# A change to a kernel

A Trainium2 kernel in raw Bass. Each change is traced through the code before it is run; then its result is given, and at the end why.

## The inputs

From the reference program:

~~~python
kernel_name = 'mk_xattn_seq_d1_seqx_r2_e184a8'
~~~

The reference program's inputs, by name, type and shape:

~~~text
x: float32 [2, 2048, 640]
ctx_2048: float32 [2, 154, 1024]
L0_xattn_Wq: float32 [640, 640]
L0_xattn_Wk: float32 [640, 1024]
L0_xattn_Wv: float32 [640, 1024]
L0_xattn_Wk_ip: float32 [640, 1024]
L0_xattn_Wv_ip: float32 [640, 1024]
L0_xattn_Wo: float32 [640, 640]
L0_xattn_bo: float32 [640]
~~~

## The kernel

This version passes the check below.

~~~python
from contextlib import ExitStack
import numpy as np
import concourse.bass as bass
from concourse import mybir
ACT = mybir.ActivationFunctionType
ALU = mybir.AluOpType
AXIS = mybir.AxisListType
F32 = mybir.dt.float32
F32R = mybir.dt.float32r
P = 128
BATCHES, SEQ, C, CTX_C = 2, 2048, 640, 1024
HEADS, KEYS, BRANCHES = 20, 77, 2
D = C // HEADS
SCALE = float(np.float32(1.0) / np.sqrt(np.float32(D)))
GROUP = P // D
GROUPS = C // P
CTX_CHUNKS = CTX_C // P
N = 256
SUB = N // P
TILES = BATCHES * SEQ // N
STEPS = TILES // BATCHES
UNITS = TILES * GROUPS
BLK = GROUP * KEYS
SHIFT_ROW = 3 * D
STACK = SHIFT_ROW + BRANCHES
MAXES = SUB * BRANCHES
A_ITEMS = MAXES + 1
SPREAD_LAG = 5
OUT_LAG = 10
HALF = D // 2
PIECES = [(0, 1), (1, 2), (2, 4), (4, 6), (6, 8)]
DMA = 16
class Unit:
    def __init__(self, t, c):
        carry, c = divmod(c, GROUPS * BATCHES)
        self.t, self.c = t + carry, c
        self.batch, self.g = divmod(c, GROUPS)
        self.slot = c % 2
        self.fixed = isinstance(self.t, int)
    def plus(self, k):
        return Unit(self.t, self.c + k)
    def tile_plus(self, k):
        return Unit(self.t, self.c - self.g + k * GROUPS)
    def number(self, scale=1, plus=0):
        return self.t * (GROUPS * BATCHES * scale) + (self.c * scale + plus)
    def tile(self, scale=1, plus=0):
        return self.t * (BATCHES * scale) + (self.batch * scale + plus)
    def uses_of_slot(self, scale=1):
        return self.t * (GROUPS * BATCHES // 2 * scale) + (self.c // 2 + 1) * scale
    def exists(self):
        return not self.fixed or 0 <= self.t < STEPS
def wait(eng, sem, value):
    if not isinstance(value, int) or value > 0:
        eng.wait_ge(sem, value)
def build(nc, x_d, ctx_d, wq_d, wk_d, wv_d, wo_d, bo_d, out_d):
    with ExitStack() as stack:
        def sbuf(name, shape, dt=F32, scope=stack):
            return scope.enter_context(nc.sbuf_tensor(name, shape, dt))
        def psum(name):
            return stack.enter_context(nc.psum_tensor(name, [P, 512], F32))
        def sem(name):
            return stack.enter_context(nc.semaphore(name))
        wq_hi = sbuf("wq_hi", [P, GROUPS, C], F32R)
        wo_hi = sbuf("wo_hi", [P, GROUPS, C], F32R)
        with ExitStack() as raw:
            wq_raw = sbuf("wq_raw", [P, GROUPS, C], scope=raw)
            wo_raw = sbuf("wo_raw", [P, GROUPS, C], scope=raw)
        wq_lo = sbuf("wq_lo", [P, GROUPS, C], F32R)
        wo_lo = sbuf("wo_lo", [P, GROUPS, C], F32R)
        k_stack = sbuf("k_stack", [P, BRANCHES, HEADS, BATCHES, KEYS], F32R)
        k_diag = sbuf("k_diag", [P, BRANCHES, GROUPS, BATCHES, GROUP, KEYS], F32R)
        v = sbuf("v", [P, BRANCHES, BATCHES, C])
        bo = sbuf("bo", [P, GROUPS])
        ident = sbuf("ident", [P, P])
        sum_first = sbuf("sum_first", [P, D])
        sum_one = sbuf("sum_one", [P, 2 * D])
        low_rows = sbuf("low_rows", [P, 1])
        spread = sbuf("spread", [P, BRANCHES * GROUPS, GROUP, D], F32R)
        x_raw = sbuf("x_raw", [P, GROUPS, N])
        x_hi = sbuf("x_hi", [P, BATCHES, GROUPS, N], F32R)
        x_lo = sbuf("x_lo", [P, BATCHES, GROUPS, N], F32R)
        q_hi = sbuf("q_hi", [P, 2, N], F32R)
        q_stack = sbuf("q_stack", [P, 2, GROUP, N], F32R)
        row_max = sbuf("row_max", [P, 2, SUB, BRANCHES * GROUP])
        max_rows = sbuf("max_rows", [BRANCHES * GROUP, 2, N], F32R)
        with ExitStack() as before:
            stage = [sbuf(f"stage{i}", [P, CTX_CHUNKS * C], scope=before) for i in range(BRANCHES)]
            ctx = sbuf("ctx", [P, CTX_CHUNKS, BRANCHES, BATCHES, KEYS], scope=before)
        probs = sbuf("probs", [P, GROUP, BRANCHES * N])
        scaled = sbuf("scaled", [P, 2, BRANCHES * N])
        attn_hi = sbuf("attn_hi", [P, BATCHES, GROUPS, N], F32R)
        pv_sb = sbuf("pv_sb", [P, GROUPS, BRANCHES * N])
        attn_lo = sbuf("attn_lo", [P, BATCHES, GROUPS, N], F32R)
        res = sbuf("res", [P, GROUPS, N])
        inv = sbuf("inv", [P, N])
        inv_hi = sbuf("inv_hi", [P, N], F32R)
        inv_parts = sbuf("inv_parts", [P, N], F32R)
        y = sbuf("y", [P, 2, N])
        v_chan = [stage[0][:, (GROUP + 2) * BRANCHES * N + br * GROUPS * BATCHES * KEYS:][:, 0:GROUPS * BATCHES * KEYS]
                  .rearrange("p (g n) -> p g n", g=GROUPS) for br in range(BRANCHES)]
        q_ps = psum("q_ps")
        x_ps = psum("x_ps")
        a_ps = [psum("a_ps0"), psum("a_ps1")]
        b_ps = [psum("b_ps0"), psum("b_ps1")]
        pv_ps = psum("pv_ps")
        sum_ps = psum("sum_ps")
        x_loaded = sem("x_loaded")
        wq_loaded, wo_loaded = sem("wq_loaded"), sem("wo_loaded")
        bo_loaded = sem("bo_loaded")
        ctx_loaded = [sem(f"ctx_loaded{n}") for n in range(len(PIECES))]
        wk_loaded = [[sem(f"wk_loaded{br}_{n}") for n in range(len(PIECES))] for br in range(BRANCHES)]
        wv_loaded = [[sem(f"wv_loaded{br}_{n}") for n in range(len(PIECES))] for br in range(BRANCHES)]
        wq_hi_done, wq_lo_done = sem("wq_hi_done"), sem("wq_lo_done")
        wo_hi_done, wo_lo_done = sem("wo_hi_done"), sem("wo_lo_done")
        zeroed = sem("zeroed")
        consts = sem("consts")
        low_rows_done = sem("low_rows_done")
        shift_done = sem("shift_done")
        k_acc = sem("k_acc")
        k_hi_done = sem("k_hi_done")
        k_lo_done = sem("k_lo_done")
        k_copied = [sem(f"k_copied{n}") for n in range(2)]
        v_acc = sem("v_acc")
        v_kept = [sem(f"v_kept{n}") for n in range(2)]
        v_turned = sem("v_turned")
        v_done = [sem(f"v_done{n}") for n in range(2)]
        v_zeroed = sem("v_zeroed")
        probs_zeroed = sem("probs_zeroed")
        x_hi_done, x_lo_done = sem("x_hi_done"), sem("x_lo_done")
        q_acc = sem("q_acc")
        q_hi_done = sem("q_hi_done")
        q_top_done = sem("q_top_done")
        q_low_done = sem("q_low_done")
        q_third = [sem(f"q_third{s}") for s in range(2)]
        a_ready, a_drained = sem("a_ready"), sem("a_drained")
        max_in = [sem(f"max_in{s}") for s in range(2)]
        b_ready, b_drained = sem("b_ready"), sem("b_drained")
        pv_ready = sem("pv_ready")
        pv_drained = sem("pv_drained")
        inv_done = sem("inv_done")
        sums_kept = sem("sums_kept")
        inv_spread = sem("inv_spread")
        out_ready = sem("out_ready")
        scaled_done = sem("scaled_done")
        y_done = sem("y_done")
        y_added = sem("y_added")
        last_added = sem("last_added")
        attn_done = sem("attn_done")
        attn_hi_done, attn_lo_done = sem("attn_hi_done"), sem("attn_lo_done")
        res_loaded = [sem(f"res_loaded{m}") for m in range(GROUPS)]
        stored = sem("stored")
        INV_STEPS = 3
        K_ITEMS = BRANCHES * GROUPS
        k_banks = [a_ps, b_ps]
        v_banks = [[pv_ps, sum_ps], b_ps]
        turn_banks = [x_ps, pv_ps, sum_ps]
        def group_cols(g):
            return slice(g // 2 * BATCHES * KEYS, (g // 2 + 1) * BATCHES * KEYS)
        LAST = Unit(STEPS - 1, GROUPS)
        last_spread = [sum_ps, pv_ps]
        last_out = [*a_ps, *b_ps, q_ps]
        LAST_CHUNKS = [LAST.plus(m) for m in range(-GROUPS, GROUPS)]
        def last_place(c):
            return x_raw[:, c.g, :] if c.number() >= LAST.number() else res[:, c.g, :]
        block = stack.enter_context(nc.Block())
        def stages(emit):
            def pair(t):
                for c in range(GROUPS * BATCHES):
                    emit(Unit(t, c))
            pair(0)
            with emit.engine.Fori(1, STEPS - 1) as t:
                pair(t)
            pair(STEPS - 1)
        @block.sync
        def _(sp):
            def pieces(weights, br, loaded, with_ctx=False):
                w = stage[br][:].rearrange("p (k c) -> p k c", k=CTX_CHUNKS)
                for n, (first, end) in enumerate(PIECES):
                    if with_ctx:
                        sp.dma_start(ctx[:, first:end], ctx_d[:, first:end]).then_inc(ctx_loaded[n], DMA)
                    sp.dma_start(w[:, first:end], weights[br, :, first:end]).then_inc(loaded[br][n], DMA)
            pieces(wk_d, 0, wk_loaded, with_ctx=True)
            pieces(wk_d, 1, wk_loaded)
            sp.dma_start(wq_raw[:], wq_d).then_inc(wq_loaded, DMA)
            sp.dma_start(x_raw[:], x_d[0, 0]).then_inc(x_loaded, DMA)
            sp.dma_start(bo[:], bo_d).then_inc(bo_loaded, DMA)
            sp.wait_ge(k_acc, 1)
            pieces(wv_d, 0, wv_loaded)
            sp.wait_ge(k_acc, 2)
            pieces(wv_d, 1, wv_loaded)
            sp.dma_start(wo_raw[:], wo_d).then_inc(wo_loaded, DMA)
            sp.wait_ge(x_lo_done, 1)
            sp.dma_start(x_raw[:], x_d[0, 1]).then_inc(x_loaded, DMA)
            def maxima(u):
                wait(sp, a_drained, u.number(A_ITEMS, A_ITEMS))
                for br in range(BRANCHES):
                    sp.dma_start(q_stack[SHIFT_ROW + br:SHIFT_ROW + br + 1, u.slot].bitcast(F32),
                                 max_rows[br * GROUP:(br + 1) * GROUP, u.slot, :].bitcast(F32)).then_inc(max_in[u.slot], DMA)
            def store(c):
                wait(sp, y_added, c.number(1, 1))
                sp.dma_start(out_d[c.t, c.batch, :, c.g, :], res[:, c.g, :]).then_inc(stored, DMA)
            def load_residual(c):
                wait(sp, stored, c.number(DMA, (1 - GROUPS) * DMA))
                if c.fixed and c.number() == 0:
                    sp.wait_ge(v_acc, BRANCHES)
                sp.dma_start(res[:, c.g, :], x_d[c.t, c.batch, :, c.g, :]).then_inc(res_loaded[c.g], DMA)
            def third_block(u):
                wait(sp, q_top_done, u.number(1, 1))
                sp.dma_start(q_stack[2 * D:3 * D, u.slot].bitcast(F32),
                             q_stack[0:D, u.slot].bitcast(F32)).then_inc(q_third[u.slot], DMA)
            def emit(u):
                ahead = u.tile_plus(2)
                if u.plus(1).exists():
                    maxima(u.plus(1))
                if u.plus(2).exists():
                    third_block(u.plus(2))
                if u.plus(-OUT_LAG).exists():
                    store(u.plus(-OUT_LAG))
                if u.plus(GROUPS - OUT_LAG).exists():
                    load_residual(u.plus(GROUPS - OUT_LAG))
                if u.g == 2 and ahead.exists():
                    wait(sp, x_lo_done, u.tile(1, 2))
                    sp.dma_start(x_raw[:], x_d[ahead.t, ahead.batch]).then_inc(x_loaded, DMA)
            third_block(Unit(0, 0))
            maxima(Unit(0, 0))
            third_block(Unit(0, 1))
            emit.engine = sp
            stages(emit)
            for n, c in enumerate(LAST_CHUNKS):
                sp.wait_ge(last_added, n + 1)
                sp.dma_start(out_d[c.t, c.batch, :, c.g, :], last_place(c)).then_inc(stored, DMA)
            sp.wait_ge(stored, TILES * GROUPS * DMA)
        @block.gpsimd
        def _(pool):
            nc.gpsimd.memset(ident[:], 0.0).then_inc(consts, 1)
            pool.wait_ge(consts, 1)
            nc.gpsimd.affine_select(out=ident[:], in_=ident[:], compare_op=ALU.not_equal, fill=1.0, base=0,
                                    pattern=[[-1, P]], channel_multiplier=1).then_inc(consts, 1)
            nc.gpsimd.memset(sum_one[:], 0.0).then_inc(consts, 1)
            nc.gpsimd.memset(sum_first[:], 1.0).then_inc(consts, 1)
            pool.wait_ge(consts, 4)
            nc.gpsimd.memset(sum_one[:, D - 1:2 * D:HALF], 1.0).then_inc(consts, 1)
            for c in (0, HALF):
                nc.gpsimd.memset(sum_first[:, c + 1:c + BRANCHES * GROUPS], 0.0).then_inc(consts, 1)
            nc.gpsimd.memset(k_diag[:, 1].bitcast(F32), 0.0).then_inc(zeroed, 1)
            nc.gpsimd.memset(spread[:].bitcast(F32), 0.0).then_inc(consts, 1)
            for step, row in enumerate((0, HALF)):
                pool.wait_ge(consts, 8 + step)
                nc.gpsimd.affine_select(out=spread[:], in_=spread[:], compare_op=ALU.not_equal, fill=1.0, base=-row,
                                        pattern=[[-1, BRANCHES * GROUPS], [-D, GROUP], [0, D]],
                                        channel_multiplier=1).then_inc(consts, 1)
            def split_x(u):
                wait(pool, x_hi_done, u.tile(1, 1))
                nc.gpsimd.tensor_tensor(x_lo[:, u.batch], x_raw[:], x_hi[:, u.batch].bitcast(F32),
                                        ALU.subtract).then_inc(x_lo_done, 1)
            def add_branches(u):
                wait(pool, scaled_done, u.number(1, 1))
                s = u.slot
                nc.gpsimd.tensor_tensor(scaled[:, s, 0:N], scaled[:, s, 0:N], scaled[:, s, N:2 * N],
                                        ALU.add).then_inc(attn_done, 1)
            def attn_low(u):
                wait(pool, attn_hi_done, u.number(1, 1))
                nc.gpsimd.tensor_tensor(attn_lo[:, u.batch, u.g, :], scaled[:, u.slot, 0:N], attn_hi[:, u.batch, u.g, :].bitcast(F32),
                                        ALU.subtract).then_inc(attn_lo_done, 1)
            def add_residual(c):
                wait(pool, y_done, c.number(1, 1))
                wait(pool, res_loaded[c.g], c.tile(DMA, DMA))
                nc.gpsimd.tensor_tensor(res[:, c.g, :], y[:, c.slot, :], res[:, c.g, :], ALU.add).then_inc(y_added, 1)
            def emit(u):
                ahead, norm, chunk = u.tile_plus(1), u.plus(-1 - SPREAD_LAG), u.plus(-OUT_LAG)
                if norm.exists():
                    add_branches(norm)
                    attn_low(norm)
                if u.g == 1 and ahead.exists() and not (u.fixed and u.number() == 1):
                    split_x(ahead)
                if chunk.exists():
                    add_residual(chunk)
            split_x(Unit(0, 0))
            split_x(Unit(0, GROUPS))
            emit.engine = pool
            stages(emit)
            add_branches(LAST.plus(-1))
            attn_low(LAST.plus(-1))
            add_branches(LAST)
            for g in range(GROUPS):
                if g + 1 < GROUPS:
                    add_branches(LAST.plus(g + 1))
                attn_low(LAST.plus(g))
        @block.scalar
        def _(act):
            def q_high(u):
                wait(act, q_acc, u.number(1, 1))
                wait(act, a_ready, u.number(A_ITEMS, -A_ITEMS))
                wait(act, q_low_done, u.number(1, -1))
                nc.scalar.activation(q_hi[:, u.slot, :], q_ps[:, 0:N], ACT.Copy).then_inc(q_hi_done, 1)
            def q_top(u, heads):
                wait(act, b_ready, u.number(GROUP, -GROUP))
                wait(act, q_hi_done, u.number(1, 1))
                for j in heads:
                    done = nc.scalar.activation(q_stack[0:D, u.slot, j, :],
                                                q_hi[j * D:(j + 1) * D, u.slot, :].bitcast(F32), ACT.Copy)
                    if j == GROUP - 1:
                        done.then_inc(q_top_done, 1)
            def exp(u, j):
                wait(act, b_ready, u.number(GROUP, j + 1))
                if j == 0:
                    wait(act, pv_ready, u.number())
                nc.scalar.activation(probs[0:KEYS, j, :], b_ps[j % 2][0:KEYS, :], ACT.Exp).then_inc(b_drained, 1)
            def keep_pv(u):
                wait(act, pv_ready, u.number(1, 1))
                wait(act, scaled_done, u.number(1, 1 - SPREAD_LAG))
                nc.scalar.activation(pv_sb[:, u.g, :], pv_ps[:], ACT.Copy).then_inc(pv_drained, 1)
            def split_x(u):
                wait(act, x_loaded, u.tile(DMA, DMA))
                wait(act, q_acc, u.number(1, -GROUPS))
                nc.scalar.activation(x_hi[:, u.batch], x_raw[:], ACT.Copy).then_inc(x_hi_done, 1)
            def keep_sums(u):
                wait(act, pv_ready, u.number(1, GROUPS))
                wait(act, inv_done, u.tile(INV_STEPS))
                nc.scalar.activation(inv[:], sum_ps[:, 0:N], ACT.Copy).then_inc(sums_kept, 1)
            def add_bias(c):
                wait(act, out_ready, c.number(1, 1))
                nc.scalar.activation(y[:, c.slot, :], x_ps[:, 0:N], ACT.Identity, bias=bo[:, c.g:c.g + 1]).then_inc(y_done, 1)
            def attn_high(u):
                wait(act, attn_done, u.number(1, 1))
                nc.scalar.activation(attn_hi[:, u.batch, u.g, :], scaled[:, u.slot, 0:N], ACT.Copy).then_inc(attn_hi_done, 1)
            def emit(u):
                before, ahead, nxt = u.tile_plus(-1), u.tile_plus(2), u.plus(2)
                norm, chunk = u.plus(-1 - SPREAD_LAG), u.plus(-OUT_LAG)
                exp(u, 0)
                exp(u, 1)
                if u.plus(-1).exists():
                    keep_pv(u.plus(-1))
                if u.g == 0 and before.exists():
                    keep_sums(before)
                exp(u, 2)
                if norm.exists():
                    attn_high(norm)
                exp(u, 3)
                if nxt.exists():
                    q_high(nxt)
                    q_top(nxt, range(GROUP))
                if chunk.exists():
                    add_bias(chunk)
                if u.g == GROUPS - 1 and ahead.exists():
                    split_x(ahead)
                if u.fixed and u.number() == 0:
                    split_x(Unit(0, GROUPS))
                if u.fixed and u.number() in range(GROUPS):
                    weight_high(wo_hi[:, u.g], wo_raw[:, u.g], wo_loaded, wo_hi_done)
            def weight_high(hi, raw, loaded, done):
                act.wait_ge(loaded, DMA)
                nc.scalar.activation(hi, raw, ACT.Copy).then_inc(done, 1)
            def keys_high(item):
                br, g = divmod(item, GROUPS)
                act.wait_ge(k_acc, br + 1)
                if g >= 2:
                    act.wait_ge(k_lo_done, item - 1)
                for j in range(GROUP):
                    rows = slice(j * D, (j + 1) * D)
                    done = nc.scalar.activation(
                        k_diag[rows, br, g, :, j, :],
                        k_banks[br][g % 2][rows, group_cols(g)].rearrange("p (b n) -> p b n", b=BATCHES),
                        ACT.Copy, scale=SCALE)
                done.then_inc(k_hi_done, 1)
                act.wait_ge(k_hi_done, item + 1)
                for j in range(GROUP):
                    nc.scalar.activation(k_stack[0:D, br, g * GROUP + j],
                                         k_diag[j * D:(j + 1) * D, br, g, :, j, :].bitcast(F32),
                                         ACT.Copy).then_inc(k_copied[0], 1)
            def keep_v(br):
                act.wait_ge(v_acc, br + 1)
                nc.scalar.activation(v_chan[br][:, 0::2],
                                     v_banks[br][0][:, 0:3 * BATCHES * KEYS].rearrange("p (g n) -> p g n", g=3),
                                     ACT.Copy).then_inc(v_kept[0], 1)
            def place_v(item):
                br, g = divmod(item, GROUPS)
                act.wait_ge(v_turned, item + 1)
                nc.scalar.activation(v[0:KEYS, br, :, g * P:(g + 1) * P],
                                     turn_banks[item % 3][0:KEYS, 0:BATCHES * P].rearrange("p (b c) -> p b c", b=BATCHES),
                                     ACT.Copy).then_inc(v_done[0], 1)
            act.wait_ge(zeroed, 2)
            for item in range(GROUPS):
                keys_high(item)
            weight_high(wq_hi[:], wq_raw[:], wq_loaded, wq_hi_done)
            split_x(Unit(0, 0))
            for item in range(GROUPS, K_ITEMS):
                keys_high(item)
            keep_v(0)
            q_high(Unit(0, 0))
            q_top(Unit(0, 0), range(GROUP))
            act.wait_ge(v_zeroed, 1)
            for item in range(0, GROUPS, 2):
                place_v(item)
            keep_v(1)
            q_high(Unit(0, 1))
            for item in range(GROUPS + 1, K_ITEMS, 2):
                place_v(item)
            q_top(Unit(0, 1), range(GROUP))
            act.wait_ge(probs_zeroed, 1)
            act.wait_ge(bo_loaded, DMA)
            emit.engine = act
            stages(emit)
            keep_pv(LAST.plus(GROUPS - 1))
            keep_sums(LAST)
            for g in range(-1, GROUPS):
                attn_high(LAST.plus(g))
        @block.vector
        def _(dve):
            nc.vector.memset(k_diag[:, 0].bitcast(F32), 0.0).then_inc(zeroed, 1)
            nc.vector.memset(k_stack[SHIFT_ROW:STACK].bitcast(F32), 1.0).then_inc(shift_done, 1)
            nc.vector.memset(v[64:P], 0.0).then_inc(v_zeroed, 1)
            dve.wait_ge(consts, 2)
            nc.vector.tensor_reduce(low_rows[:], ident[:].rearrange("p (j d) -> p j d", j=GROUP)[:, :, HALF:], AXIS.XY,
                                    ALU.add, negate=True).then_inc(low_rows_done, 1)
            dve.wait_ge(shift_done, 1)
            for br in range(BRANCHES):
                pick = ident[SHIFT_ROW:STACK, SHIFT_ROW + br:SHIFT_ROW + br + 1]
                nc.vector.tensor_scalar(k_stack[SHIFT_ROW:STACK, br], k_stack[SHIFT_ROW:STACK, br].bitcast(F32),
                                        pick, -1.0, ALU.mult, ALU.mult).then_inc(shift_done, 1)
            def weight_low(hi, raw, lo, hi_done, count, done):
                dve.wait_ge(hi_done, count)
                nc.vector.tensor_tensor(lo, raw, hi.bitcast(F32), ALU.subtract).then_inc(done, 1)
            def q_low(u):
                wait(dve, q_hi_done, u.number(1, 1))
                wait(dve, b_ready, u.number(GROUP, -GROUP))
                for j in range(GROUP):
                    rows = slice(j * D, (j + 1) * D)
                    done = nc.vector.tensor_tensor(q_stack[D:2 * D, u.slot, j, :], q_ps[rows, 0:N],
                                                   q_hi[rows, u.slot, :].bitcast(F32), ALU.subtract)
                done.then_inc(q_low_done, 1)
            def max_piece(u, k):
                item = u.number(A_ITEMS, k)
                sub, br = divmod(k, BRANCHES)
                wait(dve, a_ready, u.number(A_ITEMS, k + 1))
                bank = a_ps[(u.c * A_ITEMS + k) % 2]
                nc.vector.tensor_reduce(row_max[:, u.slot, sub, br * GROUP:(br + 1) * GROUP],
                                        bank[:, 0:BLK].rearrange("p (j n) -> p j n", j=GROUP), AXIS.X,
                                        ALU.max).then_inc(a_drained, 1)
            def max_turned(u):
                wait(dve, a_ready, u.number(A_ITEMS, A_ITEMS))
                wait(dve, max_in[u.slot], u.uses_of_slot(BRANCHES * DMA) - BRANCHES * DMA)
                nc.vector.tensor_copy(max_rows[:, u.slot, :],
                                      a_ps[(u.c * A_ITEMS + MAXES) % 2][0:BRANCHES * GROUP, 0:N]).then_inc(a_drained, 1)
            def invert_sums(u):
                wait(dve, sums_kept, u.tile(1, 1))
                nc.vector.reciprocal(inv[:], inv[:]).then_inc(inv_done, 1)
                wait(dve, inv_spread, u.number())
                wait(dve, inv_done, u.tile(INV_STEPS, 1))
                nc.vector.tensor_copy(inv_hi[:], inv[:]).then_inc(inv_done, 1)
                wait(dve, inv_done, u.tile(INV_STEPS, 2))
                nc.vector.scalar_tensor_tensor(out=inv_parts[:], in0=inv_hi[:].bitcast(F32), scalar=low_rows[:],
                                               in1=inv[:], op0=ALU.mult, op1=ALU.add).then_inc(inv_done, 1)
            def normalise(u, bank=x_ps):
                wait(dve, inv_spread, u.number(1, 1))
                wait(dve, pv_drained, u.number(1, 1))
                wait(dve, attn_lo_done, u.number(1, -1))
                nc.vector.tensor_tensor(scaled[:, u.slot, :], bank[:], pv_sb[:, u.g, :],
                                        ALU.mult).then_inc(scaled_done, 1)
            def finish_last(c):
                bank = last_out[c.g] if c.number() >= LAST.number() else x_ps
                dve.wait_ge(out_ready, c.number(1, 1))
                if bank is x_ps:
                    dve.wait_ge(res_loaded[c.g], c.tile(DMA, DMA))
                nc.vector.scalar_tensor_tensor(out=last_place(c), in0=bank[:, 0:N], scalar=bo[:, c.g:c.g + 1],
                                               in1=last_place(c), op0=ALU.add, op1=ALU.add).then_inc(last_added, 1)
            def emit(u):
                norm, nxt = u.plus(-1 - SPREAD_LAG), u.plus(1)
                if norm.exists():
                    normalise(norm)
                if nxt.exists():
                    for k in range(MAXES):
                        max_piece(nxt, k)
                    max_turned(nxt)
                if u.g == 0 and u.tile_plus(-1).exists():
                    invert_sums(u.tile_plus(-1))
                if u.plus(2).exists():
                    q_low(u.plus(2))
                if u.fixed and u.number() in range(GROUPS):
                    weight_low(wo_hi[:, u.g], wo_raw[:, u.g], wo_lo[:, u.g], wo_hi_done, u.g + 1, wo_lo_done)
            def keys_low(item):
                br, g = divmod(item, GROUPS)
                dve.wait_ge(k_hi_done, item + 1)
                for j in range(GROUP):
                    rows = slice(j * D, (j + 1) * D)
                    done = nc.vector.scalar_tensor_tensor(
                        out=k_stack[2 * D:3 * D, br, g * GROUP + j],
                        in0=k_banks[br][g % 2][rows, group_cols(g)].rearrange("p (b n) -> p b n", b=BATCHES),
                        scalar=SCALE, in1=k_diag[rows, br, g, :, j, :].bitcast(F32), op0=ALU.mult, op1=ALU.subtract)
                done.then_inc(k_lo_done, 1)
                for j in range(GROUP):
                    nc.vector.tensor_copy(k_stack[D:2 * D, br, g * GROUP + j],
                                          k_diag[j * D:(j + 1) * D, br, g, :, j, :].bitcast(F32)).then_inc(k_copied[1], 1)
            def keep_v(br):
                dve.wait_ge(v_acc, br + 1)
                nc.vector.tensor_copy(v_chan[br][:, 1::2],
                                      v_banks[br][1][:, 0:2 * BATCHES * KEYS].rearrange("p (g n) -> p g n", g=2)
                                      ).then_inc(v_kept[1], 1)
            def place_v(item):
                br, g = divmod(item, GROUPS)
                dve.wait_ge(v_turned, item + 1)
                nc.vector.tensor_copy(v[0:KEYS, br, :, g * P:(g + 1) * P],
                                      turn_banks[item % 3][0:KEYS, 0:BATCHES * P].rearrange("p (b c) -> p b c", b=BATCHES)
                                      ).then_inc(v_done[1], 1)
            for item in range(GROUPS):
                keys_low(item)
            weight_low(wq_hi[:], wq_raw[:], wq_lo[:], wq_hi_done, 1, wq_lo_done)
            for item in range(GROUPS, K_ITEMS):
                keys_low(item)
            keep_v(0)
            q_low(Unit(0, 0))
            nc.vector.memset(probs[64:P], 0.0).then_inc(probs_zeroed, 1)
            for k in range(MAXES):
                max_piece(Unit(0, 0), k)
            dve.wait_ge(v_zeroed, 1)
            max_turned(Unit(0, 0))
            for item in range(1, GROUPS, 2):
                place_v(item)
            keep_v(1)
            for item in range(GROUPS, K_ITEMS, 2):
                place_v(item)
            q_low(Unit(0, 1))
            dve.wait_ge(bo_loaded, DMA)
            dve.wait_ge(low_rows_done, 1)
            emit.engine = dve
            stages(emit)
            normalise(LAST.plus(-1))
            invert_sums(LAST)
            for g in range(GROUPS):
                finish_last(LAST_CHUNKS[g])
                normalise(LAST.plus(g), last_spread[g % 2])
            for c in LAST_CHUNKS[GROUPS:]:
                finish_last(c)
        @block.tensor
        def _(pe):
            PASSES = 3
            def three_pass(out, hi, lo, moving_hi, moving_lo):
                passes = [(hi, moving_hi), (lo, moving_hi), (hi, moving_lo)]
                steps = [(*p, k) for p in passes for k in range(GROUPS - 1)] + [(*p, GROUPS - 1) for p in passes]
                for n, (w, m, k) in enumerate(steps):
                    yield lambda w=w, m=m, k=k, n=n: nc.tensor.matmul(
                        out, w(k), m(k), start=(n == 0), stop=(n == len(steps) - 1), skip_group_check=True)
            def project_q(u):
                cols = slice(u.g * P, (u.g + 1) * P)
                steps = list(three_pass(q_ps[:, 0:N], lambda k: wq_hi[:, k, cols], lambda k: wq_lo[:, k, cols],
                                        lambda k: x_hi[:, u.batch, k, :], lambda k: x_lo[:, u.batch, k, :]))
                def first():
                    if u.g == 0:
                        wait(pe, x_lo_done, u.tile(1, 1))
                    wait(pe, q_low_done, u.number())
                    steps[0]()
                return [first, *steps[1:-1], lambda: steps[-1]().then_inc(q_acc, 1)]
            def max_scores(u, k):
                sub, br = divmod(k, BRANCHES)
                if k == 0:
                    wait(pe, q_hi_done, u.number(1, 1))
                wait(pe, a_drained, u.number(A_ITEMS, k - 1))
                nc.tensor.matmul(a_ps[(u.c * A_ITEMS + k) % 2][:, 0:BLK], q_hi[:, u.slot, sub * P:(sub + 1) * P],
                                 k_diag[:, br, u.g, u.batch].rearrange("p j n -> p (j n)"),
                                 start=True, stop=True).then_inc(a_ready, 1)
            def turn_maxima(u):
                wait(pe, a_drained, u.number(A_ITEMS, MAXES))
                for sub in range(SUB):
                    done = nc.tensor.transpose(
                        a_ps[(u.c * A_ITEMS + MAXES) % 2][0:BRANCHES * GROUP, sub * P:(sub + 1) * P],
                        row_max[:, u.slot, sub, :], ident[:])
                done.then_inc(a_ready, 1)
            def scores(u, j):
                if j == 0:
                    wait(pe, q_low_done, u.number(1, 1))
                    wait(pe, q_third[u.slot], u.uses_of_slot(DMA))
                    wait(pe, max_in[u.slot], u.uses_of_slot(BRANCHES * DMA))
                wait(pe, b_drained, u.number(GROUP, j - 1))
                for br in range(BRANCHES):
                    done = nc.tensor.matmul(b_ps[j % 2][0:KEYS, br * N:(br + 1) * N],
                                            k_stack[0:STACK, br, u.g * GROUP + j, u.batch, :],
                                            q_stack[0:STACK, u.slot, j, :], start=True, stop=True)
                done.then_inc(b_ready, 1)
            def row_sums(u):
                wait(pe, b_drained, u.number(GROUP, GROUP))
                if u.g == 0:
                    wait(pe, sums_kept, u.tile())
                for br in range(BRANCHES):
                    c = BRANCHES * u.g + br
                    first = c == 0
                    for j in range(GROUP):
                        nc.tensor.matmul(sum_ps[j * D:(j + 1) * D, 0:N],
                                         sum_first[:] if first else sum_one[:, D - 1 - c:2 * D - 1 - c],
                                         probs[:, j, br * N:(br + 1) * N], start=first,
                                         stop=(c == BRANCHES * GROUPS - 1), skip_group_check=True)
            def weigh_values(u):
                wait(pe, pv_drained, u.number())
                for br in range(BRANCHES):
                    for j in range(GROUP):
                        h = u.g * GROUP + j
                        done = nc.tensor.matmul(pv_ps[j * D:(j + 1) * D, br * N:(br + 1) * N],
                                                v[:, br, u.batch, h * D:(h + 1) * D],
                                                probs[:, j, br * N:(br + 1) * N], start=True, stop=True)
                done.then_inc(pv_ready, 1)
            def spread_matmuls(u, bank):
                for br in range(BRANCHES):
                    sel = spread[:, BRANCHES * u.g + br].rearrange("p j d -> p (j d)")
                    done = nc.tensor.matmul(bank[:, br * N:(br + 1) * N], sel, inv_parts[:], start=True, stop=True)
                done.then_inc(inv_spread, 1)
            def spread_inverse(u):
                if u.g == 0:
                    wait(pe, inv_done, u.tile(INV_STEPS, INV_STEPS))
                wait(pe, scaled_done, u.number())
                wait(pe, y_done, u.number(1, 1 + SPREAD_LAG - OUT_LAG))
                spread_matmuls(u, x_ps)
            def project_out(c):
                cols = slice(c.g * P, (c.g + 1) * P)
                steps = list(three_pass(x_ps[:, 0:N], lambda k: wo_hi[:, k, cols], lambda k: wo_lo[:, k, cols],
                                        lambda k: attn_hi[:, c.batch, k, :], lambda k: attn_lo[:, c.batch, k, :]))
                needs = {0: (attn_hi_done, GROUPS - 1), 2 * (GROUPS - 1): (attn_lo_done, GROUPS - 1),
                         PASSES * (GROUPS - 1): (attn_hi_done, GROUPS), PASSES * GROUPS - 1: (attn_lo_done, GROUPS)}
                def run(n):
                    if n == 0:
                        wait(pe, scaled_done, c.number(1, OUT_LAG - SPREAD_LAG))
                        if c.fixed and c.number() > LAST_CHUNKS[0].number():
                            pe.wait_ge(last_added, c.number() - LAST_CHUNKS[0].number())
                    if c.g == 0 and n in needs:
                        part, count = needs[n]
                        wait(pe, part, c.number(1, count))
                    done = steps[n]()
                    if n == len(steps) - 1:
                        done.then_inc(out_ready, 1)
                return [lambda n=n: run(n) for n in range(len(steps))]
            def end_last_tiles():
                def spread_last(g):
                    if g == 0:
                        pe.wait_ge(inv_done, LAST.tile(INV_STEPS, INV_STEPS))
                    elif g == 1:
                        pe.wait_ge(pv_drained, UNITS)
                    else:
                        pe.wait_ge(scaled_done, LAST.number(1, g - 1))
                    spread_matmuls(LAST.plus(g), last_spread[g % 2])
                def grow(k):
                    chunks = [(last_out[m][:, 0:N], slice(m * P, (m + 1) * P)) for m in range(GROUPS)]
                    pe.wait_ge(attn_hi_done, LAST.number(1, k + 1))
                    for out, cols in chunks:
                        for w in (wo_hi, wo_lo):
                            nc.tensor.matmul(out, w[:, k, cols], attn_hi[:, LAST.batch, k, :],
                                             start=(k == 0 and w is wo_hi), stop=False, skip_group_check=True)
                    pe.wait_ge(attn_lo_done, LAST.number(1, k + 1))
                    for out, cols in chunks:
                        done = nc.tensor.matmul(out, wo_hi[:, k, cols], attn_lo[:, LAST.batch, k, :], start=False,
                                                stop=(k == GROUPS - 1), skip_group_check=True)
                        if k == GROUPS - 1:
                            done.then_inc(out_ready, 1)
                for g in range(GROUPS):
                    run(project_out(LAST_CHUNKS[g]))
                    spread_last(g)
                    if g >= 2:
                        grow(g - 2)
                grow(GROUPS - 2)
                grow(GROUPS - 1)
            def run(steps):
                for step in steps:
                    step()
            def emit(u):
                nxt, norm, chunk = u.plus(1), u.plus(-SPREAD_LAG), u.plus(-OUT_LAG)
                q = project_q(u.plus(2)) if u.plus(2).exists() else []
                def find_max(k):
                    if nxt.exists():
                        max_scores(nxt, k) if k < MAXES else turn_maxima(nxt)
                find_max(0)
                find_max(1)
                scores(u, 0)
                scores(u, 1)
                run(q[:5])
                find_max(2)
                scores(u, 2)
                find_max(3)
                run(q[5:7])
                scores(u, 3)
                run(q[7:10])
                find_max(MAXES)
                run(q[10:])
                if chunk.exists():
                    run(project_out(chunk))
                row_sums(u)
                if norm.exists() and norm.g > 0:
                    spread_inverse(norm)
                weigh_values(u)
                if norm.exists() and norm.g == 0:
                    spread_inverse(norm)
                if u.fixed and u.number() == OUT_LAG - 1:
                    pe.wait_ge(wo_lo_done, GROUPS)
            def project_ctx(banks, weights_loaded, br, chunks, done_sem):
                w = stage[br][:].rearrange("p (k c) -> p k c", k=CTX_CHUNKS)
                for k in chunks:
                    for n, (first, _) in enumerate(PIECES):
                        if k == first:
                            pe.wait_ge(ctx_loaded[n], DMA)
                            pe.wait_ge(weights_loaded[br][n], DMA)
                    for g in range(GROUPS):
                        done = nc.tensor.matmul(banks[g % 2][:, group_cols(g)], w[:, k, g * P:(g + 1) * P],
                                                ctx[:, k, br].rearrange("p b n -> p (b n)"), start=(k == 0 and g < 2),
                                                stop=(k == CTX_CHUNKS - 1), skip_group_check=True)
                    if k == CTX_CHUNKS - 1:
                        done.then_inc(done_sem, 1)
            def turn_v(item):
                br, g = divmod(item, GROUPS)
                pe.wait_ge(v_kept[g % 2], br + 1)
                if item >= 3:
                    pe.wait_ge(v_done[(item - 3) % 2], (item - 3) // 2 + 1)
                for b in range(BATCHES):
                    done = nc.tensor.transpose(turn_banks[item % 3][0:KEYS, b * P:(b + 1) * P],
                                               v_chan[br][:, g, b * KEYS:(b + 1) * KEYS], ident[:])
                done.then_inc(v_turned, 1)
            for br in range(BRANCHES):
                project_ctx(k_banks[br], wk_loaded, br, range(CTX_CHUNKS), k_acc)
            project_ctx(v_banks[0], wv_loaded, 0, range(CTX_CHUNKS), v_acc)
            pe.wait_ge(wq_lo_done, 1)
            for step in project_q(Unit(0, 0)):
                step()
            pe.wait_ge(k_lo_done, K_ITEMS)
            pe.wait_ge(consts, 10)
            first = Unit(0, 0)
            for chunks, between in (
                    (range(0, 4), [lambda: max_scores(first, 0), lambda: max_scores(first, 1)]),
                    (range(4, 5), [lambda: max_scores(first, 2), lambda: max_scores(first, 3)]),
                    (range(5, 6), [lambda: turn_maxima(first), lambda: turn_v(0), lambda: turn_v(1)]),
                    (range(6, 7), [lambda: turn_v(2), lambda: turn_v(3), lambda: turn_v(4)]),
                    (range(7, 8), project_q(Unit(0, 1)))):
                project_ctx(v_banks[1], wv_loaded, 1, chunks, v_acc)
                for step in between:
                    step()
            for item in range(GROUPS, K_ITEMS):
                turn_v(item)
            for n in range(2):
                pe.wait_ge(v_done[n], K_ITEMS // 2)
                pe.wait_ge(k_copied[n], K_ITEMS * GROUP)
            pe.wait_ge(shift_done, 1 + BRANCHES)
            emit.engine = pe
            stages(emit)
            end_last_tiles()
def kernel(x, ctx_2048, L0_xattn_Wq, L0_xattn_Wk, L0_xattn_Wv, L0_xattn_Wk_ip, L0_xattn_Wv_ip, L0_xattn_Wo, L0_xattn_bo):
    import concourse.bacc as bacc
    from concourse.bass_utils import run_bass_kernel_spmd
    def chunked(w):
        w = np.asarray(w)
        return np.ascontiguousarray(w.T.reshape(w.shape[1] // P, P, w.shape[0]).transpose(1, 0, 2))
    x = np.asarray(x)
    ctx = np.asarray(ctx_2048)
    arrays = {
        "x_in": np.ascontiguousarray(x.reshape(BATCHES, STEPS, N, GROUPS, P).transpose(1, 0, 4, 3, 2)),
        "ctx_in": np.ascontiguousarray(ctx.reshape(BATCHES, BRANCHES, KEYS, CTX_CHUNKS, P).transpose(4, 3, 1, 0, 2)),
        "wq_in": chunked(L0_xattn_Wq),
        "wk_in": np.stack([chunked(L0_xattn_Wk), chunked(L0_xattn_Wk_ip)]),
        "wv_in": np.stack([chunked(L0_xattn_Wv), chunked(L0_xattn_Wv_ip)]),
        "wo_in": chunked(L0_xattn_Wo),
        "bo_in": np.ascontiguousarray(np.asarray(L0_xattn_bo).reshape(GROUPS, P).T),
    }
    nc = bacc.Bacc("TRN2", target_bir_lowering=False, num_devices=1)
    args = [nc.dram_tensor(name, a.shape, mybir.dt.from_np(a.dtype), kind="ExternalInput").ap()
            for name, a in arrays.items()]
    out = nc.dram_tensor("y_out", (STEPS, BATCHES, P, GROUPS, N), F32, kind="ExternalOutput").ap()
    build(nc, *args, out)
    y = run_bass_kernel_spmd(nc, [arrays], core_ids=[0]).results[0]["y_out"]
    return np.ascontiguousarray(y.transpose(1, 0, 4, 3, 2)).reshape(BATCHES, SEQ, C)
~~~

## The check

Each version is built for the chip and then run in the instruction-level simulator with its race detector on. The run must end, and the outputs must be finite and agree with the reference within bounds. A version can fail by a data race, a semaphore race, a deadlock, NaN or inf, wrong values, a read of memory that it has not written, or a refusal by the build. The simulator fills memory that was never written with NaN and refuses most reads of bytes that still belong to an earlier tile.

## Change 1, to the kernel above

~~~diff
--- before.py
+++ after.py
@@ -81,8 +81,8 @@
         x_lo = sbuf("x_lo", [P, BATCHES, GROUPS, N], F32R)
         q_hi = sbuf("q_hi", [P, 2, N], F32R)
         q_stack = sbuf("q_stack", [P, 2, GROUP, N], F32R)
-        row_max = sbuf("row_max", [P, 2, SUB, BRANCHES * GROUP])
-        max_rows = sbuf("max_rows", [BRANCHES * GROUP, 2, N], F32R)
+        row_max = sbuf("row_max", [P, 2, BRANCHES, GROUP, SUB])
+        max_rows = sbuf("max_rows", [BRANCHES * SUB * GROUP, 2, P], F32R)
         with ExitStack() as before:
             stage = [sbuf(f"stage{i}", [P, CTX_CHUNKS * C], scope=before) for i in range(BRANCHES)]
             ctx = sbuf("ctx", [P, CTX_CHUNKS, BRANCHES, BATCHES, KEYS], scope=before)
@@ -157,8 +157,7 @@
         def group_cols(g):
             return slice(g // 2 * BATCHES * KEYS, (g // 2 + 1) * BATCHES * KEYS)
         LAST = Unit(STEPS - 1, GROUPS)
-        last_spread = [sum_ps, pv_ps]
-        last_out = [*a_ps, *b_ps, q_ps]
+        last_out = [x_ps, pv_ps, x_ps, pv_ps, x_ps, *a_ps, *b_ps, q_ps]
         LAST_CHUNKS = [LAST.plus(m) for m in range(-GROUPS, GROUPS)]
         def last_place(c):
             return x_raw[:, c.g, :] if c.number() >= LAST.number() else res[:, c.g, :]
@@ -195,7 +194,8 @@
                 wait(sp, a_drained, u.number(A_ITEMS, A_ITEMS))
                 for br in range(BRANCHES):
                     sp.dma_start(q_stack[SHIFT_ROW + br:SHIFT_ROW + br + 1, u.slot].bitcast(F32),
-                                 max_rows[br * GROUP:(br + 1) * GROUP, u.slot, :].bitcast(F32)).then_inc(max_in[u.slot], DMA)
+                                 max_rows[br * SUB * GROUP:(br + 1) * SUB * GROUP, u.slot, :].bitcast(F32)
+                                 ).then_inc(max_in[u.slot], DMA)
             def store(c):
                 wait(sp, y_added, c.number(1, 1))
                 sp.dma_start(out_d[c.t, c.batch, :, c.g, :], res[:, c.g, :]).then_inc(stored, DMA)
@@ -434,14 +434,14 @@
                 sub, br = divmod(k, BRANCHES)
                 wait(dve, a_ready, u.number(A_ITEMS, k + 1))
                 bank = a_ps[(u.c * A_ITEMS + k) % 2]
-                nc.vector.tensor_reduce(row_max[:, u.slot, sub, br * GROUP:(br + 1) * GROUP],
+                nc.vector.tensor_reduce(row_max[:, u.slot, br, :, sub],
                                         bank[:, 0:BLK].rearrange("p (j n) -> p j n", j=GROUP), AXIS.X,
                                         ALU.max).then_inc(a_drained, 1)
             def max_turned(u):
                 wait(dve, a_ready, u.number(A_ITEMS, A_ITEMS))
                 wait(dve, max_in[u.slot], u.uses_of_slot(BRANCHES * DMA) - BRANCHES * DMA)
                 nc.vector.tensor_copy(max_rows[:, u.slot, :],
-                                      a_ps[(u.c * A_ITEMS + MAXES) % 2][0:BRANCHES * GROUP, 0:N]).then_inc(a_drained, 1)
+                                      a_ps[(u.c * A_ITEMS + MAXES) % 2][0:BRANCHES * SUB * GROUP, 0:P]).then_inc(a_drained, 1)
             def invert_sums(u):
                 wait(dve, sums_kept, u.tile(1, 1))
                 nc.vector.reciprocal(inv[:], inv[:]).then_inc(inv_done, 1)
@@ -457,12 +457,12 @@
                 wait(dve, attn_lo_done, u.number(1, -1))
                 nc.vector.tensor_tensor(scaled[:, u.slot, :], bank[:], pv_sb[:, u.g, :],
                                         ALU.mult).then_inc(scaled_done, 1)
-            def finish_last(c):
-                bank = last_out[c.g] if c.number() >= LAST.number() else x_ps
+            def finish_last(n):
+                c = LAST_CHUNKS[n]
                 dve.wait_ge(out_ready, c.number(1, 1))
-                if bank is x_ps:
+                if c.number() < LAST.number():
                     dve.wait_ge(res_loaded[c.g], c.tile(DMA, DMA))
-                nc.vector.scalar_tensor_tensor(out=last_place(c), in0=bank[:, 0:N], scalar=bo[:, c.g:c.g + 1],
+                nc.vector.scalar_tensor_tensor(out=last_place(c), in0=last_out[n][:, 0:N], scalar=bo[:, c.g:c.g + 1],
                                                in1=last_place(c), op0=ALU.add, op1=ALU.add).then_inc(last_added, 1)
             def emit(u):
                 norm, nxt = u.plus(-1 - SPREAD_LAG), u.plus(1)
@@ -526,11 +526,15 @@
             stages(emit)
             normalise(LAST.plus(-1))
             invert_sums(LAST)
-            for g in range(GROUPS):
-                finish_last(LAST_CHUNKS[g])
-                normalise(LAST.plus(g), last_spread[g % 2])
-            for c in LAST_CHUNKS[GROUPS:]:
-                finish_last(c)
+            finish_last(0)
+            normalise(LAST, sum_ps)
+            finish_last(1)
+            for g in (1, 2, 3):
+                normalise(LAST.plus(g), sum_ps)
+                finish_last(g + 1)
+            normalise(LAST.plus(4), sum_ps)
+            for n in range(GROUPS, 2 * GROUPS):
+                finish_last(n)
         @block.tensor
         def _(pe):
             PASSES = 3
@@ -560,11 +564,8 @@
                                  start=True, stop=True).then_inc(a_ready, 1)
             def turn_maxima(u):
                 wait(pe, a_drained, u.number(A_ITEMS, MAXES))
-                for sub in range(SUB):
-                    done = nc.tensor.transpose(
-                        a_ps[(u.c * A_ITEMS + MAXES) % 2][0:BRANCHES * GROUP, sub * P:(sub + 1) * P],
-                        row_max[:, u.slot, sub, :], ident[:])
-                done.then_inc(a_ready, 1)
+                nc.tensor.transpose(a_ps[(u.c * A_ITEMS + MAXES) % 2][0:BRANCHES * SUB * GROUP, 0:P],
+                                    row_max[:, u.slot].rearrange("p r j s -> p (r j s)"), ident[:]).then_inc(a_ready, 1)
             def scores(u, j):
                 if j == 0:
                     wait(pe, q_low_done, u.number(1, 1))
@@ -608,17 +609,19 @@
                 wait(pe, scaled_done, u.number())
                 wait(pe, y_done, u.number(1, 1 + SPREAD_LAG - OUT_LAG))
                 spread_matmuls(u, x_ps)
-            def project_out(c):
+            def project_out(c, bank=x_ps):
                 cols = slice(c.g * P, (c.g + 1) * P)
-                steps = list(three_pass(x_ps[:, 0:N], lambda k: wo_hi[:, k, cols], lambda k: wo_lo[:, k, cols],
+                steps = list(three_pass(bank[:, 0:N], lambda k: wo_hi[:, k, cols], lambda k: wo_lo[:, k, cols],
                                         lambda k: attn_hi[:, c.batch, k, :], lambda k: attn_lo[:, c.batch, k, :]))
                 needs = {0: (attn_hi_done, GROUPS - 1), 2 * (GROUPS - 1): (attn_lo_done, GROUPS - 1),
                          PASSES * (GROUPS - 1): (attn_hi_done, GROUPS), PASSES * GROUPS - 1: (attn_lo_done, GROUPS)}
                 def run(n):
                     if n == 0:
                         wait(pe, scaled_done, c.number(1, OUT_LAG - SPREAD_LAG))
-                        if c.fixed and c.number() > LAST_CHUNKS[0].number():
-                            pe.wait_ge(last_added, c.number() - LAST_CHUNKS[0].number())
+                        if bank is not x_ps:
+                            pe.wait_ge(pv_drained, UNITS)
+                        if c.fixed and c.number() >= LAST_CHUNKS[2].number():
+                            pe.wait_ge(last_added, c.g - 1)
                     if c.g == 0 and n in needs:
                         part, count = needs[n]
                         wait(pe, part, c.number(1, count))
@@ -630,14 +633,12 @@
                 def spread_last(g):
                     if g == 0:
                         pe.wait_ge(inv_done, LAST.tile(INV_STEPS, INV_STEPS))
-                    elif g == 1:
-                        pe.wait_ge(pv_drained, UNITS)
                     else:
-                        pe.wait_ge(scaled_done, LAST.number(1, g - 1))
-                    spread_matmuls(LAST.plus(g), last_spread[g % 2])
+                        pe.wait_ge(scaled_done, LAST.number(1, g))
+                    spread_matmuls(LAST.plus(g), sum_ps)
                 def grow(k):
-                    chunks = [(last_out[m][:, 0:N], slice(m * P, (m + 1) * P)) for m in range(GROUPS)]
                     pe.wait_ge(attn_hi_done, LAST.number(1, k + 1))
+                    chunks = [(bank[:, 0:N], slice(m * P, (m + 1) * P)) for m, bank in enumerate(last_out[GROUPS:])]
                     for out, cols in chunks:
                         for w in (wo_hi, wo_lo):
                             nc.tensor.matmul(out, w[:, k, cols], attn_hi[:, LAST.batch, k, :],
@@ -648,13 +649,23 @@
                                                 stop=(k == GROUPS - 1), skip_group_check=True)
                         if k == GROUPS - 1:
                             done.then_inc(out_ready, 1)
-                for g in range(GROUPS):
-                    run(project_out(LAST_CHUNKS[g]))
-                    spread_last(g)
-                    if g >= 2:
-                        grow(g - 2)
-                grow(GROUPS - 2)
-                grow(GROUPS - 1)
+                def chunk(n):
+                    run(project_out(LAST_CHUNKS[n], last_out[n]))
+                chunk(0)
+                chunk(1)
+                spread_last(0)
+                chunk(2)
+                spread_last(1)
+                grow(0)
+                chunk(3)
+                spread_last(2)
+                grow(1)
+                spread_last(3)
+                chunk(4)
+                grow(2)
+                spread_last(4)
+                grow(3)
+                grow(4)
             def run(steps):
                 for step in steps:
                     step()
~~~

### Trace

1. Hunks in order.
- `row_max` becomes [P, 2, BRANCHES, GROUP, SUB], and `max_rows` becomes [16, 2, 128].
- `last_spread` goes. `last_out` grows to ten banks: x, pv, x, pv, x, a0, a1, b0, b1, q.
- `maxima` on SP reads 8 partitions of `max_rows` per branch.
- `max_piece` writes a strided slice of `row_max`. `max_turned` copies [16, 128].
- `finish_last` takes an index n and reads `last_out[n]`.
- The DVE tail is reordered, and all last normalises use `sum_ps`.
- `turn_maxima` is one transpose of 16 columns.
- `project_out` takes a bank. It gains a `pv_drained` wait for a bank other than x and has a changed `last_added` wait.
- `spread_last` changes waits and banks, and `grow` now takes its banks from `last_out[GROUPS:]`. The PE tail is reordered with `chunk(n)`.

2. Constants. D = 32, GROUP = 4, GROUPS = 5, TILES = 16, STEPS = 8, UNITS = 80. `LAST` is Unit(7, 5), number 75. `LAST_CHUNKS` carries numbers 70 to 79. SPREAD_LAG is 5 and OUT_LAG is 10.

3. Maxima layout. Does the row order still match `q_stack`? A slot of `row_max` has 2*4*2 = 16 columns in order r, j, s. The transpose gives partition r*8 + j*2 + s with 128 query columns. For branch br the DMA reads partitions 8br to 8br+7, 1024 elements in order j, s, p. The destination row is [1, 4, 256], element j*256 + n with n = s*128 + p. The orders agree. The shapes [1,4,256] and [8,128] hold equal counts. The earlier pair [1,4,256] and [4,256] also differed in rank, so strict shape equality is not demanded; whether the builder takes a different split is not visible, and a small refusal risk stays.

4. Maxima operands. `row_max[:, u.slot, br, :, sub]` is [128, 4] with step 2, and the reduce over [128, 4, 77] yields [128, 4]. The four pieces k = 0..3 cover (sub, br) = (0,0), (0,1), (1,0), (1,1), which is all 16 columns. `turn_maxima` waits `a_drained` at 5u+4, so all four reduces have completed. The output [16, 128] fp32 fills 512 bytes of one bank, and the 16 columns of `row_max` are contiguous for the stationary side. `a_ready` still rises once per item, five per unit. `max_turned` waits 5u+5 and the previous DMAs of the slot through `max_in`. Middle unit 41: the transpose waits 209, and the copy waits 210. These agree with A_ITEMS.

5. State of the counters when the PE leaves `stages`. In emit(79) on PE, `chunk` is 69, so `out_ready` is 70 after `project_out(69)`. `norm` is 74 with g = 4, so `spread_inverse` of unit 74 runs, its last increment bringing `inv_spread` to 75 (units 0 to 74). `weigh_values(79)` brings `pv_ready` to 80. On DVE, emit(79) normalises unit 73, so `scaled_done` is 74. The tail's `normalise(LAST.plus(-1))` handles 74 and gives 75. It needs `inv_spread` 75, which is met.

6. PE `chunk(0)`: project_out(70, x_ps). The first step runs `wait(pe, scaled_done, c.number(1, OUT_LAG - SPREAD_LAG))` = 70 + 5 = 75, met by the normalise of 74. The `last_added` wait needs c.number() >= 72, so it is skipped. As c.g is 0, `needs` wants `attn_hi_done` 74 then 75, and the same for `attn_lo_done`. Pool's `add_branches(LAST.plus(-1))` and `attn_low(LAST.plus(-1))` plus ACT's `attn_high(LAST.plus(-1))` supply the fifth part. ACT reaches that after `keep_pv` of 79 and `keep_sums(LAST)`, which need `pv_ready` 80 and `inv_done` 45; the latter comes from the previous tile. `out_ready` becomes 71.

7. PE `chunk(1)`: project_out(71, pv_ps). Is the old `scaled_done` wait satisfiable at this earlier place? The unit is Unit(7, 1), so the line `wait(pe, scaled_done, c.number(1, OUT_LAG - SPREAD_LAG))` asks for 70 + 1 + 5 = 76. It is not conditional on the bank: the new `if bank is not x_ps` only adds `pv_drained` 80. So the 76th increment is needed, and `scaled_done` is incremented only in `normalise`, once per unit. The 76th is `normalise(LAST, sum_ps)`.

8. Who frees that normalise? On DVE the order is normalise(74), `invert_sums(LAST)`, `finish_last(0)`, then `normalise(LAST, sum_ps)`. `finish_last(0)` waits `out_ready` 71, which is met, and `res_loaded[0]`. Then the normalise waits `inv_spread` at u.number(1, 1) = 76. `inv_spread` is 75 and is incremented only in `spread_matmuls`. The next call is `spread_last(0)`, placed after `chunk(1)` on the same PE queue.

9. The cycle. PE stands at `scaled_done` >= 76 before the first matmul of chunk 71. DVE stands at `inv_spread` >= 76. PE would issue `spread_last(0)` only after passing. In the old order `spread_last(0)` preceded project_out(71), so the same wait closed there. Here it does not close. No other engine increments either semaphore: ACT waits `attn_done` for unit 75, Pool waits `scaled_done` 76, and SP waits `last_added` 2.

10. Remaining places. `chunk(2)` wants `scaled_done` 77 while only `spread_last(0)` precedes it, which is a second cycle of the same kind; `chunk(3)` wants 78 before `spread_last(2)`, a third. `spread_last(g)` waiting 75 + g for the single `sum_ps` buffer is consistent with normalise of unit 74 + g. `last_added` at c.g - 1 for chunks 72, 73, 74 gives 1, 2, 3, each matching the earlier reader of the same bank. `grow` uses banks a, b and q. None of these is reached.

11. Weighing. The maxima relayout holds in values and in ordering, leaving only a slight doubt over the DMA's differing dimensions. The tail holds a cycle certain on every schedule: PE at chunk 71 needs normalise of 75, which needs the spread matmuls queued behind it. No data race is seen before that point. The forecast is that the run stops with engines waiting for ever.

Verdict before the run: it deadlocks (chance of passing: 2 in 100).

### Result

The version deadlocked.

~~~text
DeadlockException: Deadlock detected!
simulate(): machine quiescent with 20 timeline(s) still parked — deadlock:
  core 0 I-1902: parked on SemWait { wait: SyncWait { sync_type: semaphore, id: 174, ant_name: Some("attn_done"), wait_mode: sem_ge_imm, wait_value: Some(76), wait_reg: None }, receive_overhead_ns: 8 }
  core 0 I-2908: parked on SemWait { wait: SyncWait { sync_type: semaphore, id: 168, ant_name: Some("inv_spread"), wait_mode: sem_ge_imm, wait_value: Some(76), wait_reg: None }, receive_overhead_ns: 11 }
  core 0 I-509: parked on SemWait { wait: SyncWait { sync_type: semaphore, id: 173, ant_name: Some("last_added"), wait_mode: sem_ge_imm, wait_value: Some(2), wait_reg: None }, receive_overhead_ns: 0 }
  core 0 I-5742: parked on SemWait { wait: SyncWait { sync_type: semaphore, id: 170, ant_name: Some("scaled_done"), wait_mode: sem_ge_imm, wait_value: Some(76), wait_reg: None }, receive_overhead_ns: 12 }
  core 0 I-780: parked on SemWait { wait: SyncWait { sync_type: semaphore, id: 170, ant_name: Some("scaled_done"), wait_mode: sem_ge_imm, wait_value: Some(76), wait_reg: None }, receive_overhead_ns: 35 }
[cut]
~~~

## Trying a fix

Steps 7 to 9 found it: I-5742 or I-780 is the PE's `scaled_done` 76 in `project_out`, and I-2908 is DVE's `inv_spread` 76. Step 10 names the same slip at chunks 2 and 3. Only chunk 70 still follows a spread in `x_ps`, so only later chunks drop the wait.

~~~diff
--- before.py
+++ after.py
@@ -618,5 +618,6 @@
                 def run(n):
                     if n == 0:
-                        wait(pe, scaled_done, c.number(1, OUT_LAG - SPREAD_LAG))
+                        if not c.fixed or c.number() <= LAST_CHUNKS[0].number():
+                            wait(pe, scaled_done, c.number(1, OUT_LAG - SPREAD_LAG))
                         if bank is not x_ps:
                             pe.wait_ge(pv_drained, UNITS)
~~~

Chunk 71 then needs only `pv_drained` 80, and `spread_last(0)` follows. Chunks 72, 73 and 74 keep `last_added` 1, 2 and 3, the reads that free their banks; `spread_last` keeps its guard on `sum_ps`. Walking DVE, Pool and PE to `grow(4)` finds no further cycle. The risk is a race hidden by the stop, or wrong values from the maxima layout; both look small. Chance of passing: 92 in 100.

The patched version passed the check.

The pass confirms that the cycle is gone and shows no further deadlock, race or wrong value behind it; the patched version was not run on a chip. The patch cures the fault and gives up no part of the change: the dropped waits guarded nothing that units 71 to 74 touch. The tail, the `sum_ps` chain and the maxima hunks passed together, so none is proven alone. No other printed place needs mending.

## Why change 1 failed

The deciding rule comes from the code: a queue cannot pass a wait whose increment needs a later instruction of that queue. In the passing kernel `spread_last(0)` came before the chunk of unit 71, so the same wait was met. The Trainium skill's hang page names unsatisfiable semaphore waits as a cause of hangs, so a chip would hang too (not run).

The trace in hindsight. The forecast was right. Steps 7 to 9 decided it, and they hold. Step 1 is false in "`last_out` grows to ten banks": it has ten entries on seven distinct banks. The further cycles of step 10 recount correctly: unit 72 wants 77 with 76 reachable, and unit 73 wants 78 with 77 reachable. The patched version has neither, since those units no longer wait for `scaled_done`. The doubt of step 3 over differing DMA dimensions is settled for the build and the simulator: the failing version was built and ran to the tail, and the patched version keeps those lines and passed.

To carry over. When a chunk of work is moved ahead of another on one engine's queue, recompute each wait it carries with its unit number, and check that the increment it needs does not depend on work now queued behind it.
